# A change to a kernel

A Trainium2 kernel in raw Bass. Each change is traced through the code before it is run; then its result is given, and at the end why.

## The inputs

From the reference program:

~~~python
kernel_name = 'mk_cond_resid_d4_seqx_r4_4c448d'
~~~

The reference program's inputs, by name, type and shape:

~~~text
x: float32 [4, 512, 256]
itok_B_0_8: int32 [4]
itok_B_0_7: int32 [4]
itok_B_0_2: int32 [4]
L0_cond_W1: float32 [10, 256, 64]
L0_cond_b1: float32 [10, 64]
L0_cond_W2: float32 [10, 64, 256]
L0_cond_b2: float32 [10, 256]
L0_cond_gamma: float32 [10, 256]
L0_cond_beta: float32 [10, 256]
L1_cond_weight: float32 [8, 256, 256]
L1_cond_bias: float32 [8, 256]
L2_cond_expert_wi: float32 [4, 256, 1024]
L2_cond_expert_wo: float32 [4, 1024, 256]
L2_cond_share_wi: float32 [3, 256, 1024]
L2_cond_share_wo: float32 [3, 1024, 256]
L2_cond_gate_vecs: float32 [3, 4]
L2_cond_gate_w1: float32 [1024, 256]
L2_cond_gate_w2: float32 [256, 4]
L3_cond_W1: float32 [256, 64]
L3_cond_b1: float32 [64]
L3_cond_v: float32 [64]
~~~

## The kernel

This version passes the check below. Parts that the changes do not touch are left out, as marked.

~~~python
from contextlib import ExitStack
import concourse.bass as bass
from concourse import mybir
ALU = mybir.AluOpType
ACT = mybir.ActivationFunctionType
AX = mybir.AxisListType
F32 = mybir.dt.float32
F32R = mybir.dt.float32r
BF16 = mybir.dt.bfloat16
I32 = mybir.dt.int32
P = 128
NEG = -1e30
# ... lines 13 to 22 stand in the diff
    L1_weight, L1_bias,
    L2_expert_wi, L2_expert_wo, L2_share_wi, L2_share_wo, L2_gate_vecs, L2_gate_w1, L2_gate_w2,
    L3_W1, L3_b1, L3_v, out,
):
    B, S, D = x.shape
    KD = D // P
    R = S // P
    A = L0_W1.shape[2]
    F = L2_share_wi.shape[2]
    CH = F // P
    NETS = 2 + L2_share_wi.shape[0]
    NG = NETS - 1
    SLOTS = NETS * CH
    PAIRS = SLOTS // 2
    RING = 4
    AHEAD = RING - 1
    HALVES = 2 * NETS
    HP = CH // 4
    NT = L2_gate_vecs.shape[0]
# ... lines 42 to 56 stand in the diff
        def psum(name, shape):
            return ctx.enter_context(nc.psum_tensor(name, shape, F32))
        def sem(name):
            return ctx.enter_context(nc.semaphore(name))
        ident = sb("ident", [P, P])
# ... lines 62 to 66 left out
        half_pow = sb("half_pow", [P, R])
# ... lines 68 to 87 left out
        x_rows = sb("x_rows", [P, R, D])
        w1 = sb("w1", [P, KD, A])
        w1_hi = sb("w1_hi", [P, KD, A], F32R)
        w1_lo = sb("w1_lo", [P, KD, A], F32R)
        w2 = sb("w2", [A + 1, D])
        w2_hi = sb("w2_hi", [A + 1, D], F32R)
        w2_lo = sb("w2_lo", [A + 1, D], F32R)
        b1 = sb("b1", [A, 1])
        gamma = sb("gamma", [P, KD])
        beta = sb("beta", [P, KD])
        subj_w = sb("subj_w", [P, KD, D])
        subj_wT_hi = sb("subj_wT_hi", [P, KD, D], F32R)
        subj_wT_lo = sb("subj_wT_lo", [P, KD, D], F32R)
        subj_b = sb("subj_b", [P, KD])
        xbT = sb("xbT", [P, KD, S])
        hT = sb("hT", [A, S])
        hT_hi = sb("hT_hi", [A + 1, S], F32R)
        hT_lo = sb("hT_lo", [A + 1, S], F32R)
        norm = sb("norm", [P, R, D])
        stats = sb("stats", [P, R, 6])
        mean = sb("mean", [P, R])
        mean_gap = sb("mean_gap", [P, R])
        var_eps = sb("var_eps", [P, R])
        rstd = sb("rstd", [P, R])
        x1T = sb("x1T", [P, KD, S])
        next_x2T = sb("next_x2T", [P, KD, S])
        opT_hi = sb("opT_hi", [P, KD, S], F32R)
        opT_lo = sb("opT_lo", [P, KD, S], F32R)
        x2T_hi = sb("x2T_hi", [P, KD, S], F32R)
        x2T_lo = sb("x2T_lo", [P, KD, S], F32R)
        raw_wi = sb("raw_wi", [P, 2, KD, F // 2])
        raw_wo = sb("raw_wo", [P, 2, CH // 2, D])
# ... lines 120 to 151 left out
        rden_late = sb("rden_late", [P, R])
        out_rows = sb("out_rows", [P, R, D])
        ps_hid = psum("ps_hid", [P, 2, S])
# ... lines 155 to 161 stand in the diff
        par_step, par_exp_done, par_l2_ready = sem("par_step"), sem("par_exp_done"), sem("par_l2_ready")
        x2_hi_ready, x2_lo_ready = sem("x2_hi_ready"), sem("x2_lo_ready")
        w_hi_ready, w_lo_ready = sem("w_hi_ready"), sem("w_lo_ready")
# ... lines 165 to 175 stand in the diff
                                    "val_hi val_lo prefix suffix max1 max2 max3 "
                                    "arg0 arg1 arg2 phi0 plo0 phi1 phi2 plo2 phi3 plo3 "
                                    "den0 rden0 out0 out1 den1 rden1 out2 out3")
        c_pool = Steps(sem("c_pool"), "arg3 plo1")
        e_pe = Steps(sem("e_pe"), "gate_h logits rows0 att0 rows1 att1 score_row score_col out0 out1 out2 out3")
        e_act = Steps(sem("e_act"), "last0 gate_exp gated0 gated1 gated2 x3hi0 x3hi1 att0 rows0 att1 rows1 val_hi score_col max0 exp0 exp1 exp2 exp3 late0 late1 late2 late3")
        e_dve = Steps(sem("e_dve"), "par mask gate_h gate_max gate_rec gates comb0 comb1 comb2 comb3 last1 ones x3lo0 x3lo1 "
# ... lines 183 to 185 left out
        e_pool = Steps(sem("e_pool"), "comb0 comb1 comb2 val_lo arg3 plo1 late0 late1 late2 late3")
        block = ctx.enter_context(nc.Block())
        def f32(ap):
            return ap.bitcast(F32)
# ... lines 190 to 197 left out
        def rows_half(h):
            return slice(h * HS, (h + 1) * HS)
        def chunks(q, last):
            if not (last and q >= SLOTS - CH):
                return [(q // 2, q % 2, slice(0, S), slice(0, S))]
            pair, rows = PAIRS - CH // 2 + q % (CH // 2), rows_half(int(q > HALF0_END))
# ... lines 204 to 216 left out
        def _(sp):
            lang_row, subj_row, type_row = (a.rearrange("(o b) -> o b", o=1) for a in (lang_id, subj_id, type_id))
            def load_x(i):
                sp.dma_start(x_rows[:], x[bass.ds(i, 1)].rearrange("o (r p) d -> p (o r) d", p=P)).then_inc(x_in, 16)
# ... lines 221 to 233 left out
            def load_half(b, h, kind):
                slot, net, part = h % 2, h // 2, h % 2
                if not (isinstance(b, int) and b == 0 and h < 2):
                    sp.wait_ge(w_lo_ready, b * PAIRS + HP * (h - 1))
                cols = slice(part * (F // 2), (part + 1) * (F // 2))
                if net < 2:
                    e = bass.ds(kind + net, 1)
                    wi, wo = L2_expert_wi[e, :, cols], L2_expert_wo[e, cols]
                else:
                    wi, wo = L2_share_wi[net - 2:net - 1, :, cols], L2_share_wo[net - 2:net - 1, cols]
                sp.dma_start(raw_wi[:, slot], wi.rearrange("o (k p) f -> p (o k) f", p=P)).then_inc(raw_in[slot], 16)
                sp.dma_start(raw_wo[:, slot], wo.rearrange("o (c p) d -> p (o c) d", p=P)).then_inc(raw_in[slot], 16)
            def store(i, half, final=False):
                _, _, dve_s, _, n = c_steps(i, final)
                sp.wait_ge(dve_s.sem, dve_s.at(n, f"out{2 * half + 1}"))
                store_rows(i, half, out_rows)
            def store_rows(i, half, src):
                rows = slice(half * (S // 2), (half + 1) * (S // 2))
                sp.dma_start(out[bass.ds(i, 1), rows].rearrange("o (r p) d -> p (o r) d", p=P),
                             src[:, 2 * half:2 * half + 2]).then_inc(out_stored, 16)
# ... lines 254 to 268 stand in the diff
                batch(b, False, False)
            batch(B - 1, False, True)
            for half in range(2):
                sp.wait_ge(e_pool.sem, e_pool.at(0, f"late{2 * half + 1}"))
                store_rows(LATE, half, norm)
            for half in range(2):
                store(B - 1, half, True)
            sp.wait_ge(out_stored, 32 * B)
        @block.tensor
        def _(pe):
            mm = nc.tensor.matmul
            def product(dst, pairs, before_lo=None, before_last_hi=None):
                for t, (lh, ll, rh, _) in enumerate(pairs):
                    if before_last_hi and t == len(pairs) - 1:
                        pe.wait_ge(*before_last_hi)
                    mm(dst, ll, rh, start=(t == 0), stop=False)
                    mm(dst, lh, rh, start=False, stop=False)
                if before_lo:
                    pe.wait_ge(*before_lo)
# ... lines 288 to 299 stand in the diff
                        last = nc.tensor.transpose(ps_side[:, k, r * P:(r + 1) * P], x_rows[:, r, k * P:(k + 1) * P], ident[:])
                    last.then_inc(a_pe.sem, 1)
# ... lines 302 to 312 stand in the diff
                    pe.wait_ge(a_pool.sem, a_pool.at(i, "w1_lo"))
                    product(ps_side[0:A, 0], [(w1_hi[:, k], w1_lo[:, k], opT_hi[:, k], opT_lo[:, k]) for k in range(KD)],
                            (a_dve.sem, a_dve.at(i, "xlo1"))).then_inc(a_pe.sem, 1)
                if slot == A_SLOT["adapt"]:
                    for t in range(2):
                        if t == 0:
                            pe.wait_ge(a_pool.sem, a_pool.at(i, "w2_lo"))
# ... lines 320 to 330 stand in the diff
                    for r in range(R):
                        last = nc.tensor.transpose(ps_side[:, k, r * P:(r + 1) * P], norm[:, r, k * P:(k + 1) * P], ident[:])
                    last.then_inc(a_pe.sem, 1)
                if 0 <= slot - A_SLOT["y"] < KD:
                    o = slot - A_SLOT["y"]
                    pe.wait_ge(a_act.sem, a_act.at(i, "x1hi0"))
# ... lines 337 to 342 stand in the diff
            def nets_in_sbuf(i, nets):
                pe.wait_ge(evac_act, NG * i + nets)
                pe.wait_ge(evac_dve, NG * i + nets)
            def gate_terms(first_net, end_net):
                if first_net == 0:
                    pe.wait_ge(gate_in, 32)
                for o in range(KD):
                    for c in range(first_net * KD, end_net * KD):
                        last = mm(ps_side[:, 0, o:o + 1], gate_w1[:, c, o * P:(o + 1) * P], netT[:, c // KD, c % KD, 0:1],
# ... lines 352 to 428 left out
            def last_rows():
                for h in range(2):
# ... lines 431 to 434 left out
                    rows = rows_half(h)
                    if h == 0:
                        pooled((0,), LATE, "late", range(0, R // 2))
                    product(ps_hid[0:A, h, 0:HS], [(att_w_hi[:, k], att_w_lo[:, k], opT_hi[:, k, rows], opT_lo[:, k, rows]) for k in range(KD)],
                            (e_dve.sem, e_dve.at(0, f"x3lo{h}"))).then_inc(e_pe.sem, 1)
# ... lines 440 to 460 stand in the diff
                net, tiles, c = q // CH, chunks(q, True), q % (CH // 2)
                if q == SLOTS - CH:
                    pe.wait_ge(evac_act, NG * b + net - 2)
                    pe.wait_ge(evac_dve, NG * b + net - 2)
                w, half = tiles[0][0] % RING, int(q > HALF0_END)
                def term(wo, hid, n, k, start=False, stop=False):
                    return mm(ps_net[:, net % 2, half, k * HS:(k + 1) * HS], wo[:, w, n, k * P:(k + 1) * P], hid[:, q % 2, tiles[n][3]],
                              start=start, stop=stop, skip_group_check=True)
                pe.wait_ge(hid_hi_ready, b * SLOTS + q + 1)
# ... lines 470 to 473 left out
                pe.wait_ge(hid_lo_ready, b * SLOTS + q + 1)
# ... lines 475 to 478 left out
            def second_product(b, q, first, halved):
# ... lines 480 to 493 left out
                for k in range(KD):
                    cols = slice(k * P, (k + 1) * P)
# ... lines 496 to 498 left out
                for k in range(KD):
                    cols = slice(k * P, (k + 1) * P)
                    last = mm(ps_net[:, net % 2, k], wo_hi[:, w, q % 2, cols], hid_lo[:, q % 2], start=False, stop=(c == CH - 1))
                last.then_inc(net_chunk_done, 1)
            def batch(b, first, last):
                for q in range(SLOTS):
# ... lines 505 to 507 left out
                    if not last:
                        stage_a(q, b + 1, not first)
                    if q == (END_GATE_PART if last else GATE_PART):
                        if not last:
                            pe.wait_ge(a_dve.sem, a_dve.at(b + 1, "x2T0"))
# ... lines 513 to 515 left out
                        last_gates(q)
                    if q >= 1:
                        second_product(b, q - 1, first, last)
# ... lines 519 to 529 stand in the diff
            batch(B - 1, False, True)
            last_rows()
            for q in range(SLOTS):
                if q == C_SLOT["out"]:
                    late_pooled()
                    keep_warm(WARM_OUT, ps_side[:, 1])
                attention(q, B - 1, True)
        @block.scalar
        def _(act):
            fn = nc.scalar.activation
            def stage_a(slot, i, after_c):
                if 0 <= slot - A_SLOT["xT"] < KD:
                    k = slot - A_SLOT["xT"]
                    act.wait_ge(a_pe.sem, a_pe.at(i, f"xT{k}"))
                    if after_c:
                        act.wait_ge(c_pe.sem, c_pe.at(i - 2, "att"))
                    fn(opT_hi[:, k], ps_side[:, k], ACT.Copy).then_inc(a_act.sem, 1)
                if slot == A_SLOT["hid"]:
                    act.wait_ge(a_pe.sem, a_pe.at(i, "hid"))
                    fn(hT[:], ps_side[0:A, 0], ACT.Relu, bias=b1[:]).then_inc(a_act.sem, 1)
                if slot == A_SLOT["subj_w"]:
                    act.wait_ge(a_pe.sem, a_pe.at(i, "subj_wT"))
                    fn(subj_wT_hi[:].rearrange("p k d -> p (k d)"), ps_side[:, 1], ACT.Copy).then_inc(a_act.sem, 1)
                if 0 <= slot - A_SLOT["x1_hi"] < KD:
                    k = slot - A_SLOT["x1_hi"]
                    act.wait_ge(a_dve.sem, a_dve.at(i, f"x1T{k}"))
                    fn(opT_hi[:, k], x1T[:, k], ACT.Copy).then_inc(a_act.sem, 1)
# ... lines 557 to 612 left out
            def split_weights(b, p, free):
                w, half = p % RING, p // HP
                act.wait_ge(raw_in[half % 2], 32 * ((HALVES // 2) * b + half // 2 + 1))
                if free:
                    act.wait_ge(net_chunk_done, b * SLOTS + 2 * (p - RING) + 2)
                c = slice((p % HP) * 2 * P, (p % HP + 1) * 2 * P)
                fn(wi_hi[:, w], raw_wi[:, half % 2, :, c], ACT.Copy)
                fn(wo_hi[:, w], raw_wo[:, half % 2, 2 * (p % HP):2 * (p % HP) + 2], ACT.Copy).then_inc(w_hi_ready, 1)
            def split_x2(b):
                for k in range(KD):
                    act.wait_ge(a_dve.sem, a_dve.at(b, f"x2T{k}"))
                    fn(x2T_hi[:, k], next_x2T[:, k], ACT.Copy).then_inc(x2_hi_ready, 1)
# ... lines 625 to 635 left out
            def batch(b, first, last):
                for q in range(SLOTS):
# ... lines 638 to 641 left out
                    if first and q == 0:
                        act.wait_ge(par_step, 2)
                        fn(gate_prob[:], gate_prob[:], ACT.Exp, scale=1.0 / GATE_TEMP).then_inc(par_exp_done, 1)
# ... lines 645 to 647 left out
                    elif p is not None:
                        split_weights(b + 1, p - PAIRS, True)
                    if not first and not (last and q >= C_SLOT["out"]):
                        stage_c(q, b - 1)
                    if not last:
                        stage_a(q, b + 1, not first)
                    if q % CH == 0 and q >= CH:
                        evacuate(b, q // CH - 1)
                    if last:
                        last_gates(q)
                if not last:
# ... lines 659 to 666 stand in the diff
            with nc.allow_non_contiguous_dma(reason="two vectors, one element to a partition"):
                act.dma_start(att_b[:], L3_b1.rearrange("(a o) -> a o", o=1)).then_inc(small_in, 16)
                act.dma_start(att_v[:], L3_v.rearrange("(a o) -> a o", o=1)).then_inc(small_in, 16)
# ... lines 670 to 680 stand in the diff
            batch(B - 1, False, True)
            last_rows()
            for q in range(SLOTS):
                attention(q, B - 1, True)
            for t in range(R):
                act.wait_ge(e_dve.sem, e_dve.at(0, "late_rden"))
                fn(norm[:, t], out_bank(t, "late")[:, 0:D], ACT.Copy, scale=rden_late[:, t:t + 1]).then_inc(e_act.sem, 1)
        @block.vector
        def _(dve):
            v = nc.vector
            def stage_a(slot, i):
                def here(name):
                    dve.wait_ge(a_dve.sem, a_dve.at(i, name))
                if slot == A_SLOT["xT"]:
                    dve.wait_ge(w1_in, 32 * (i + 1))
# ... lines 696 to 700 left out
                if slot == A_SLOT["xT"] + 1:
                    dve.wait_ge(a_in, 64 * (i + 1))
                    v.tensor_copy(w2_hi[:], w2[:]).then_inc(a_dve.sem, 1)
                if slot == A_SLOT["hid"]:
                    dve.wait_ge(a_act.sem, a_act.at(i, "hid"))
                    v.tensor_copy(hT_hi[0:A], hT[:]).then_inc(a_dve.sem, 1)
                    here("hid_hi")
                    v.tensor_tensor(hT_lo[0:A], hT[:], f32(hT_hi[0:A]), ALU.subtract).then_inc(a_dve.sem, 1)
                if slot == A_SLOT["subj_w"]:
                    dve.wait_ge(a_act.sem, a_act.at(i, "subj_w_hi"))
                    v.tensor_tensor(subj_wT_lo[:].rearrange("p k d -> p (k d)"), ps_side[:, 1],
                                    f32(subj_wT_hi[:].rearrange("p k d -> p (k d)")), ALU.subtract).then_inc(a_dve.sem, 1)
                if slot == A_SLOT["adapt"]:
                    for t in range(2):
                        dve.wait_ge(a_pe.sem, a_pe.at(i, f"adapt{t}"))
                        rows = slice(2 * t, 2 * t + 2)
                        v.tensor_tensor(norm[:, rows].rearrange("p r d -> p (r d)"), ps_side[:, t],
# ... lines 718 to 736 stand in the diff
                        v.scalar_tensor_tensor(out=xbT[:, k], in0=f32(opT_hi[:, k]), scalar=beta[:, k:k + 1], in1=f32(opT_lo[:, k]),
                                               op0=ALU.add, op1=ALU.add).then_inc(a_dve.sem, 1)
                if slot == A_SLOT["norm"]:
                    dve.wait_ge(a_pool.sem, a_pool.at(i, "rstd"))
                    for r in range(R):
                        last = v.tensor_scalar(norm[:, r], norm[:, r], mean[:, r:r + 1], rstd[:, r:r + 1], ALU.subtract, ALU.mult)
                    last.then_inc(a_dve.sem, 1)
                if 0 <= slot - A_SLOT["normT"] < KD:
                    k = slot - A_SLOT["normT"]
                    dve.wait_ge(a_pe.sem, a_pe.at(i, f"normT{k}"))
                    here(f"xb{k}")
                    v.scalar_tensor_tensor(out=x1T[:, k], in0=ps_side[:, k], scalar=gamma[:, k:k + 1], in1=xbT[:, k],
                                           op0=ALU.mult, op1=ALU.add).then_inc(a_dve.sem, 1)
# ... lines 750 to 809 left out
            def stage_c(slot, i):
                def here(name):
                    dve.wait_ge(c_dve.sem, c_dve.at(i, name))
# ... lines 813 to 836 left out
            def attention(slot, i, final):
# ... lines 838 to 840 left out
                def here(name):
                    dve.wait_ge(dve_s.sem, dve_s.at(m, name))
# ... lines 843 to 872 left out
            def output(n, i, mode):
                pe_s, _, dve_s, _, m = c_steps(i, mode == "final")
                par_c, x3_c, _, _ = c_buffers(mode == "final")
                tiles = (2 * n, 2 * n + 1)
# ... lines 877 to 891 left out
            def parameters(slot):
                par_v = par[:].rearrange("p (b n) -> p b n", n=NPAR)
                if slot == 0:
                    dve.wait_ge(small_in, 64)
                    link(v.tensor_reduce(gv_max[:], gate_vecs[:].rearrange("p (t e) -> p t e", e=NE), AX.X, ALU.max))
                    for t in range(NT):
                        ins = v.tensor_scalar(gate_prob[:, t * NE:(t + 1) * NE], gate_vecs[:, t * NE:(t + 1) * NE], gv_max[:, t:t + 1], None, ALU.subtract)
                    link(ins)
                if slot == 1:
# ... lines 901 to 903 left out
                    for t in range(NT):
                        ins = v.tensor_scalar(gate_prob[:, t * NE:(t + 1) * NE], gate_prob[:, t * NE:(t + 1) * NE],
                                              gv_sum[:, t:t + 1], None, ALU.mult)
                    link(ins)
                if slot == 2:
                    dve.wait_ge(types_in, 16)
                    link(v.tensor_copy(type_bc[:], type_bc_i[:]))
                    for t in range(NT):
                        ins = v.tensor_scalar(onehot[:, :, t], type_bc[:], float(t), None, ALU.is_equal)
                    link(ins)
                if slot == 3:
                    for e in range(2):
                        diag = gate_prob[:, e:e + (NT - 1) * (NE + 1) + 1:NE + 1]
                        for t in range(NT):
                            ins = v.tensor_scalar(pick[:, :, t], onehot[:, :, t], diag[:, t:t + 1], None, ALU.mult)
                        link(ins)
                        link(v.tensor_reduce(par_v[:, :, e:e + 1], pick[:], AX.X, ALU.add))
                if slot == 4:
                    v.tensor_tensor(par_v[:, :, 2], onehot[:, :, 1], onehot[:, :, 0], ALU.subtract)
                    for t in range(NT):
                        ins = v.tensor_scalar(par_v[:, :, 3 + t], onehot[:, :, t], -NEG, NEG, ALU.mult, ALU.add)
                    link(ins)
                if slot in (5, 6):
                    dve.wait_ge(rel_ready, 1)
                    for r in (2 * (slot - 5), 2 * (slot - 5) + 1):
                        cnt = par_v[:, :, 6 + r]
# ... lines 930 to 935 stand in the diff
                    v.tensor_tensor(x2T_lo[:, k], next_x2T[:, k], f32(x2T_hi[:, k]), ALU.subtract).then_inc(x2_lo_ready, 1)
            def evacuate(b, net):
                dve.wait_ge(net_chunk_done, b * SLOTS + (net + 1) * CH)
                if net == 1:
                    dve.wait_ge(evac_act, NG * b + 1)
                    both = netT[:, 0].rearrange("p k s -> p (k s)")
                    v.scalar_tensor_tensor(out=both, in0=ps_net[:, 1].rearrange("p k s -> p (k s)"), scalar=par_l2[:, 1:2], in1=both,
                                           op0=ALU.mult, op1=ALU.add).then_inc(evac_dve, 1)
                if net >= 2:
                    v.tensor_copy(netT[:, net - 1, 1], ps_net[:, net % 2, 1]).then_inc(evac_dve, 1)
            def batch(b, first, last):
                for q in range(SLOTS):
                    dve.wait_ge(hid_hi_ready, b * SLOTS + q + 1)
                    v.scalar_tensor_tensor(out=hid_lo[:, q % 2], in0=ps_hid[:, q % 2], scalar=0.0, in1=f32(hid_hi[:, q % 2]),
                                           op0=ALU.max, op1=ALU.subtract).then_inc(hid_lo_ready, 1)
# ... lines 951 to 963 left out
                if not last:
                    split_x2(b + 1)
                    evacuate(b, NETS - 1)
            v.memset(zeros[:], 0.0).then_inc(zeros_ready, 1)
# ... lines 968 to 971 left out
            v.memset(f32(hT_hi[A:A + 1]), 1.0)
            v.memset(f32(hT_lo[A:A + 1]), 0.0)
# ... lines 974 to 982 stand in the diff
            batch(B - 1, False, True)
            last_rows()
            for q in range(SLOTS):
# ... lines 986 to 993 left out
        def _(pool):
            g = nc.gpsimd
            def stage_a(slot, i):
                if slot == A_SLOT["xT"]:
                    pool.wait_ge(a_dve.sem, a_dve.at(i, "w1_hi"))
                    g.tensor_tensor(w1_lo[:], w1[:], f32(w1_hi[:]), ALU.subtract).then_inc(a_pool.sem, 1)
                    pool.wait_ge(a_dve.sem, a_dve.at(i, "w2_hi"))
                    g.tensor_tensor(w2_lo[:], w2[:], f32(w2_hi[:]), ALU.subtract).then_inc(a_pool.sem, 1)
                if slot == A_SLOT["stats"]:
                    pool.wait_ge(a_dve.sem, a_dve.at(i, "var_eps"))
                    g.tensor_tensor(rstd[:], var_eps[:], half_pow[:], ALU.pow).then_inc(a_pool.sem, 1)
# ... lines 1005 to 1024 left out
            def split_weights(b, p):
                w, half = p % RING, p // HP
                pool.wait_ge(w_hi_ready, b * PAIRS + p + 1)
                c = slice((p % HP) * 2 * P, (p % HP + 1) * 2 * P)
                t = slice(2 * (p % HP), 2 * (p % HP) + 2)
                g.tensor_tensor(wi_lo[:, w], raw_wi[:, half % 2, :, c], f32(wi_hi[:, w]), ALU.subtract)
                g.tensor_tensor(wo_lo[:, w], raw_wo[:, half % 2, t], f32(wo_hi[:, w]), ALU.subtract).then_inc(w_lo_ready, 1)
            def batch(b, first, last):
                for q in range(SLOTS):
# ... lines 1034 to 1040 left out
                    if not last:
                        stage_a(q, b + 1)
                    if q == (END_BASE if last else A_SLOT["base"]):
                        pool.wait_ge(x2_lo_ready, KD * (b + 1))
                        if not first:
                            pool.wait_ge(c_pe.sem, c_pe.at(b - 1, "rows1"))
                        g.tensor_tensor(x3T[:], f32(x2T_hi[:]), f32(x2T_lo[:]), ALU.add).then_inc(base_ready, 1)
            g.memset(ident[:], 0.0).then_inc(const_ready, 1)
            pool.wait_ge(const_ready, 1)
            g.affine_select(out=ident[:], in_=ident[:], compare_op=ALU.not_equal, fill=1.0, base=0,
                            pattern=[[-1, P]], channel_multiplier=1).then_inc(const_ready, 1)
# ... lines 1052 to 1061 stand in the diff
            pool.wait_ge(att_w_ready, 1)
            g.tensor_tensor(att_w_lo[:], att_w[:], f32(att_w_hi[:]), ALU.subtract).then_inc(att_w_ready, 1)
            rel = prob[:].bitcast(I32)
            g.iota(rel, pattern=[[-P, R], [1, S]], base=0, channel_multiplier=-1).then_inc(const_ready, 1)
            pool.wait_ge(const_ready, 4)
            g.tensor_scalar(jcol[:, 0], jcol_i[:], 1.0, None, ALU.add)
            g.tensor_scalar(jcol[:, 1], jcol_i[:], -1.0, float(S), ALU.mult, ALU.add)
# ... lines 1069 to 1101 left out
~~~

## The check

Each version is built for the chip and then run in the instruction-level simulator with its race detector on. The run must end, and the outputs must be finite and agree with the reference within bounds. A version can fail by a data race, a semaphore race, a deadlock, NaN or inf, wrong values, a read of memory that it has not written, or a refusal by the build. The simulator fills memory that was never written with NaN and refuses most reads of bytes that still belong to an earlier tile. The race detector takes semaphore waits and drains, with what follows from them, as order. Queue order serves between TensorE's matmuls and transposes, except in the row-tile case below; on another engine it does not order a compute instruction's write after an earlier compute instruction's read, whatever the distance. It also counts as data races, when nothing orders them, two engines on one PSUM bank and 32-partition quadrant, reads included; two matmuls from different row tiles of one tiling mode into one bank and quadrant; and two Pool instructions in which different Q7 cores both read or both write the same 16 partitions, the cores being counted from each operand's start partition. A wait on an engine's compute instruction covers its earlier compute instructions. Most reads of SBUF or PSUM bytes last written under another tensor's name are refused, padding included.

## Change 1, to the kernel above

~~~diff
--- before.py
+++ after.py
@@ -13,10 +13,10 @@
 LN_EPS = 1e-5
 GATE_TEMP = 0.1
 class Steps:
-    def __init__(self, sem, names):
-        self.sem, self.names = sem, names.split()
+    def __init__(self, sem, names, first=0):
+        self.sem, self.names, self.first = sem, names.split(), first
     def at(self, i, name):
-        return i * len(self.names) + (self.names.index(name) + 1)
+        return i * len(self.names) + (self.names.index(name) + 1 - self.first * len(self.names))
 def cond_resid_program(
     nc, x, lang_id, subj_id, type_id,
     L0_W1, L0_b1, L0_W2, L0_b2, L0_gamma, L0_beta,
@@ -42,15 +42,13 @@
     NE = L2_gate_vecs.shape[1]
     assert PAIRS % RING == 0 and HALVES % 2 == 0 and HP == 2
     A_SLOT = dict(xT=22, hid=24, subj_w=25, adapt=26, stats=27, xb=28, norm=28, normT=30, x1_hi=31, x1_lo=33, y=34, base=37)
-    PRE_SPLIT = (A_SLOT["stats"] + 1, A_SLOT["normT"] - 1, A_SLOT["normT"])
     GATE_PART = 38
     C_SLOT = dict(gate=1, logits=2, gates=3, comb=3, x3_split=5, rows=6, val=8, att=8, scores=10, prefix=11, suffix=12,
                   max=13, arg=14, exp=14, prob_hi=15, prob_lo=15, out=20)
     HS = S // 2
     HALF0_END = SLOTS - CH // 2 - 1
     END_BASE, END_GATE_PART, END_GATE = SLOTS // 2 + 2, HALF0_END, HALF0_END + 2
-    WARM_A = {A_SLOT["xT"]: 10, A_SLOT["hid"]: 5, A_SLOT["normT"]: 27}
-    WARM_OUT = 8
+    WARM_XT, WARM_HID, WARM_ADAPT, WARM_NORM, WARM_Y, WARM_OUT = 10, 4, 4, 18, 4, 8
     with ExitStack() as ctx:
         def sb(name, shape, dt=F32):
             return ctx.enter_context(nc.sbuf_tensor(name, shape, dt))
@@ -155,7 +153,7 @@
         ps_net = psum("ps_net", [P, 2, KD, S])
         ps_side = psum("ps_side", [P, 2, S])
         types_in, small_in, gate_in = sem("types_in"), sem("small_in"), sem("gate_in")
-        x_in, w1_in, a_in, subj_in, out_stored = sem("x_in"), sem("w1_in"), sem("a_in"), sem("subj_in"), sem("out_stored")
+        x0_in, x_in, w1_in, a_in, subj_in, out_stored = sem("x0_in"), sem("x_in"), sem("w1_in"), sem("a_in"), sem("subj_in"), sem("out_stored")
         raw_in = [sem("raw_in0"), sem("raw_in1")]
         zeros_ready, const_ready, const_step, rel_ready, att_w_ready = (
             sem("zeros_ready"), sem("const_ready"), sem("const_step"), sem("rel_ready"), sem("att_w_ready"))
@@ -165,11 +163,16 @@
         hid_done, hid_hi_ready, hid_lo_ready = sem("hid_done"), sem("hid_hi_ready"), sem("hid_lo_ready")
         net_chunk_done = sem("net_chunk_done")
         evac_act, evac_dve, base_ready = sem("evac_act"), sem("evac_dve"), sem("base_ready")
-        a_pe = Steps(sem("a_pe"), "xT0 xT1 hid subj_wT adapt0 adapt1 normT0 normT1 y0 y1")
-        a_act = Steps(sem("a_act"), "xhi0 xhi1 hid subj_w_hi x1hi0 x1hi1")
+        a_pe = Steps(sem("a_pe"), "xT0 xT1 hid subj_wT adapt0 adapt1 normT0 normT1 y0 y1", 1)
+        a_act = Steps(sem("a_act"), "xhi0 xhi1 hid subj_w_hi x1hi0 x1hi1", 1)
         a_dve = Steps(sem("a_dve"), "w1_hi xlo0 xlo1 w2_hi hid_hi hid_lo subj_w_lo sum0 sum1 stats sums mean var_eps "
-                                    "xb0 xb1 norm x1T0 x1T1 x1lo0 x1lo1 x2T0 x2T1")
-        a_pool = Steps(sem("a_pool"), "w1_lo w2_lo rstd")
+                                    "xb0 xb1 norm x1T0 x1T1 x1lo0 x1lo1 x2T0 x2T1", 1)
+        a_pool = Steps(sem("a_pool"), "w1_lo w2_lo rstd", 1)
+        p_pe = Steps(sem("p_pe"), "xT0 xT1 hid0 hid1 subj_wT adapt0 adapt1 normT0 normT1 y0 y1")
+        p_act = Steps(sem("p_act"), "xhi0 xhi1 hid0 hid1 subj_w_hi x1hi0 x1hi1")
+        p_dve = Steps(sem("p_dve"), "w1_hi xlo0 xlo1 w2_hi hhi0 hlo0 hhi1 hlo1 sum0 stats0 sums0 mean0 var_eps0 sum1 subj_w_lo "
+                                    "stats1 sums1 mean1 var_eps1 norm0 xb0 x1T0 norm1 x1lo0 xb1 x1T1 x1lo1 x2T0 x2T1")
+        p_pool = Steps(sem("p_pool"), "w1_lo w2_lo rstd0 rstd1")
         c_pe = Steps(sem("c_pe"), "gate_h logits rows0 rows1 att score_row score_col out0 out1 out2 out3")
         c_act = Steps(sem("c_act"), "gate_exp x3hi0 x3hi1 rows0 rows1 att score_col max0 exp0 exp1 exp2 exp3")
         c_dve = Steps(sem("c_dve"), "par mask gate_h gate_max gate_rec gates comb00 comb10 comb01 comb11 comb02 comb12 comb03 comb13 x3lo0 x3lo1 "
@@ -254,15 +257,21 @@
             def batch(b, first, last):
                 kind = sp.value_load(type_row[0:1, bass.ds(b, 1)], min_val=0, max_val=NT - 1)
                 for h in range(HALVES):
-                    load_half(b, h, kind)
+                    if not (first and h == 0):
+                        load_half(b, h, kind)
                     if h == 4 and not last:
-                        sp.wait_ge(a_dve.sem, a_dve.at(b, "x2T1"))
+                        if first:
+                            sp.wait_ge(p_dve.sem, p_dve.at(0, "x2T1"))
+                        else:
+                            sp.wait_ge(a_dve.sem, a_dve.at(b, "x2T1"))
                         load_x(b + 1)
                         load_params(b + 1)
                     if h == 8 and not first and not last:
                         for half in range(2):
                             store(b - 1, half)
-            load_x(0)
+            for h in range(2):
+                rows = slice(h * R // 2, (h + 1) * R // 2)
+                sp.dma_start(x_rows[:, rows], x[0:1, rows_half(h)].rearrange("o (r p) d -> p (o r) d", p=P)).then_inc(x0_in, 16)
             load_params(0)
             batch(0, True, False)
             with sp.Fori(1, B - 1) as b:
@@ -288,12 +297,29 @@
                 for t, (lh, _, _, rl) in enumerate(pairs):
                     last = mm(dst, lh, rl, start=False, stop=(t == len(pairs) - 1))
                 return last
+            def transpose_half(bank, src, h):
+                for k in range(KD):
+                    for r in range(R // 2):
+                        c = k * HS + r * P
+                        last = nc.tensor.transpose(bank[:, c:c + P], src[:, h * R // 2 + r, k * P:(k + 1) * P], ident[:])
+                return last
+            def transpose_subj(bank):
+                for k in range(KD):
+                    for o in range(KD):
+                        c = k * D + o * P
+                        last = nc.tensor.transpose(bank[:, c:c + P], subj_w[:, o, k * P:(k + 1) * P], ident[:])
+                return last
+            def adapt_half(bank, h):
+                for r in (2 * h, 2 * h + 1):
+                    c = slice((r % 2) * D, (r % 2 + 1) * D)
+                    rows = slice(r * P, (r + 1) * P)
+                    last = product(bank[:, c], [(hT_hi[:, rows], hT_lo[:, rows], w2_hi[:], w2_lo[:])])
+                return last
             def stage_a(slot, i, after_c):
                 if 0 <= slot - A_SLOT["xT"] < KD:
                     k = slot - A_SLOT["xT"]
                     if k == 0:
-                        pe.wait_ge(x_in, 16 * (i + 1))
-                        pe.wait_ge(const_ready, 2)
+                        pe.wait_ge(x_in, 16 * i)
                     if after_c:
                         pe.wait_ge(c_dve.sem, c_dve.at(i - 2, "out3"))
                     for r in range(R):
@@ -302,11 +328,7 @@
                 if slot == A_SLOT["subj_w"]:
                     pe.wait_ge(subj_in, 32 * (i + 1))
                     pe.wait_ge(a_dve.sem, a_dve.at(i, "xlo1"))
-                    for k in range(KD):
-                        for o in range(KD):
-                            c = k * D + o * P
-                            last = nc.tensor.transpose(ps_side[:, 1, c:c + P], subj_w[:, o, k * P:(k + 1) * P], ident[:])
-                    last.then_inc(a_pe.sem, 1)
+                    transpose_subj(ps_side[:, 1]).then_inc(a_pe.sem, 1)
                 if slot == A_SLOT["hid"]:
                     pe.wait_ge(a_act.sem, a_act.at(i, "xhi1"))
                     pe.wait_ge(a_dve.sem, a_dve.at(i, "xlo0"))
@@ -320,11 +342,7 @@
                             pe.wait_ge(a_dve.sem, a_dve.at(i, "hid_lo"))
                         else:
                             pe.wait_ge(a_dve.sem, a_dve.at(i, "subj_w_lo"))
-                        for r in (2 * t, 2 * t + 1):
-                            c = slice((r % 2) * D, (r % 2 + 1) * D)
-                            rows = slice(r * P, (r + 1) * P)
-                            last = product(ps_side[:, t, c], [(hT_hi[:, rows], hT_lo[:, rows], w2_hi[:], w2_lo[:])])
-                        last.then_inc(a_pe.sem, 1)
+                        adapt_half(ps_side[:, t], t).then_inc(a_pe.sem, 1)
                 if 0 <= slot - A_SLOT["normT"] < KD:
                     k = slot - A_SLOT["normT"]
                     pe.wait_ge(a_dve.sem, a_dve.at(i, "norm"))
@@ -337,6 +355,43 @@
                     product(ps_side[:, o], [(subj_wT_hi[:, k, o * P:(o + 1) * P], subj_wT_lo[:, k, o * P:(o + 1) * P],
                                              opT_hi[:, k], opT_lo[:, k]) for k in range(KD)],
                             (a_dve.sem, a_dve.at(i, "x1lo1")), (a_act.sem, a_act.at(i, "x1hi1"))).then_inc(a_pe.sem, 1)
+            def prologue():
+                warm = ps_net[:, 1, 1]
+                pe.wait_ge(zeros_ready, 1)
+                keep_warm(WARM_XT, warm)
+                pe.wait_ge(const_ready, 2)
+                for h in range(2):
+                    pe.wait_ge(x0_in, 16 * (h + 1))
+                    transpose_half(ps_side[:, h], x_rows, h).then_inc(p_pe.sem, 1)
+                keep_warm(WARM_HID, warm)
+                for h in range(2):
+                    rows = rows_half(h)
+                    pe.wait_ge(p_act.sem, p_act.at(0, f"xhi{h}"))
+                    pe.wait_ge(p_pool.sem, p_pool.at(0, "w1_lo"))
+                    product(ps_hid[0:A, h, 0:HS], [(w1_hi[:, k], w1_lo[:, k], opT_hi[:, k, rows], opT_lo[:, k, rows]) for k in range(KD)],
+                            (p_dve.sem, p_dve.at(0, f"xlo{h}"))).then_inc(p_pe.sem, 1)
+                pe.wait_ge(subj_in, 32)
+                transpose_subj(ps_net[:, 1, 0]).then_inc(p_pe.sem, 1)
+                keep_warm(WARM_ADAPT, warm)
+                for h in range(2):
+                    pe.wait_ge(p_pool.sem, p_pool.at(0, "w2_lo"))
+                    pe.wait_ge(p_dve.sem, p_dve.at(0, f"hlo{h}"))
+                    adapt_half(ps_net[:, 0, h], h).then_inc(p_pe.sem, 1)
+                keep_warm(WARM_NORM, warm)
+                for h in range(2):
+                    pe.wait_ge(p_dve.sem, p_dve.at(0, f"norm{h}"))
+                    transpose_half(ps_side[:, h], norm, h).then_inc(p_pe.sem, 1)
+                keep_warm(WARM_Y, warm)
+                for h in range(2):
+                    rows = rows_half(h)
+                    pe.wait_ge(p_act.sem, p_act.at(0, f"x1hi{h}"))
+                    pe.wait_ge(p_dve.sem, p_dve.at(0, "subj_w_lo"))
+                    for o in range(KD):
+                        cols = slice(o * P, (o + 1) * P)
+                        last = product(ps_hid[:, h, o * HS:(o + 1) * HS],
+                                       [(subj_wT_hi[:, k, cols], subj_wT_lo[:, k, cols], opT_hi[:, k, rows], opT_lo[:, k, rows]) for k in range(KD)],
+                                       (p_dve.sem, p_dve.at(0, f"x1lo{h}")))
+                    last.then_inc(p_pe.sem, 1)
             def keep_warm(n, bank):
                 for _ in range(n):
                     mm(bank, zeros[:, 0:P], zeros[:], start=True, stop=True)
@@ -440,21 +495,24 @@
                 pooled((0,), LATE, "late", range(R // 2, R))
             def first_product(b, q, first, halved):
                 tiles = chunks(q, halved)
+                by_rows = first and q == 0
+                if by_rows:
+                    tiles = [(0, 0, rows_half(h), rows_half(h)) for h in range(2)]
                 if len(tiles) == 2 or q % 2 == 0:
                     pe.wait_ge(w_lo_ready, b * PAIRS + tiles[0][0] + 1)
                 if not (first and q < 2):
                     pe.wait_ge(hid_lo_ready, b * SLOTS + q - 1)
-                for pair, n, rows, cols in tiles:
+                for t, (pair, n, rows, cols) in enumerate(tiles):
                     w, c = pair % RING, slice(n * P, (n + 1) * P)
                     dst = ps_hid[:, q % 2, cols]
                     for k in range(KD):
                         if q == 0:
-                            pe.wait_ge(x2_hi_ready, KD * b + k + 1)
+                            pe.wait_ge(x2_hi_ready, KD * b + (t if by_rows else k) + 1)
                         mm(dst, wi_lo[:, w, k, c], x2T_hi[:, k, rows], start=(k == 0), stop=False)
                         mm(dst, wi_hi[:, w, k, c], x2T_hi[:, k, rows], start=False, stop=False)
                     for k in range(KD):
                         if q == 0:
-                            pe.wait_ge(x2_lo_ready, KD * b + k + 1)
+                            pe.wait_ge(x2_lo_ready, KD * b + (t if by_rows else k) + 1)
                         last = mm(dst, wi_hi[:, w, k, c], x2T_lo[:, k, rows], start=False, stop=(k == KD - 1))
                 last.then_inc(hid_done, 1)
             def second_product_halved(b, q):
@@ -519,11 +577,7 @@
                     if last and q == END_GATE:
                         last_gates(q + 1)
                 second_product(b, SLOTS - 1, first, last)
-            for q in range(SLOTS):
-                if q in WARM_A:
-                    pe.wait_ge(zeros_ready, 1)
-                    keep_warm(WARM_A[q], ps_net[:, 0, 0])
-                stage_a(q, 0, False)
+            prologue()
             batch(0, True, False)
             with pe.Fori(1, B - 1) as b:
                 batch(b, False, False)
@@ -659,8 +713,20 @@
                     act.wait_ge(base_ready, b + 1)
                     split_x2(b + 1)
                     evacuate(b, NETS - 1)
-            for q in range(A_SLOT["adapt"]):
-                stage_a(q, 0, False)
+            def halves(bank):
+                return bank.rearrange("p (k s) -> p k s", k=KD)
+            kind = act.value_load(type_id.rearrange("(o b) -> o b", o=1)[0:1, 0:1], min_val=0, max_val=NT - 1)
+            for h in range(2):
+                act.wait_ge(p_pe.sem, p_pe.at(0, f"xT{h}"))
+                fn(opT_hi[:, :, rows_half(h)], halves(ps_side[:, h]), ACT.Copy).then_inc(p_act.sem, 1)
+            e, cols = bass.ds(kind, 1), slice(0, F // 2)
+            act.dma_start(raw_wi[:, 0], L2_expert_wi[e, :, cols].rearrange("o (k p) f -> p (o k) f", p=P)).then_inc(raw_in[0], 16)
+            act.dma_start(raw_wo[:, 0], L2_expert_wo[e, cols].rearrange("o (c p) d -> p (o c) d", p=P)).then_inc(raw_in[0], 16)
+            for h in range(2):
+                act.wait_ge(p_pe.sem, p_pe.at(0, f"hid{h}"))
+                fn(hT[:, rows_half(h)], ps_hid[0:A, h, 0:HS], ACT.Relu, bias=b1[:]).then_inc(p_act.sem, 1)
+            act.wait_ge(p_pe.sem, p_pe.at(0, "subj_wT"))
+            fn(subj_wT_hi[:].rearrange("p k d -> p (k d)"), ps_net[:, 1, 0], ACT.Copy).then_inc(p_act.sem, 1)
             act.wait_ge(subj_in, 32)
             act.dma_start(type_bc_i[:], type_id.rearrange("(o b) -> o b", o=1).to_broadcast([P, B])).then_inc(types_in, 16)
             act.dma_start(gate_vecs[:], L2_gate_vecs.rearrange("(o t) e -> o (t e)", o=1).to_broadcast([P, NT * NE])).then_inc(small_in, 16)
@@ -670,11 +736,15 @@
             act.dma_start(att_w[:], L3_W1.rearrange("(k p) a -> p k a", p=P)).then_inc(small_in, 16)
             act.dma_start(gate_w2[:], L2_gate_w2.rearrange("(k p) g -> p k g", p=P)).then_inc(gate_in, 16)
             act.dma_start(gate_w1[:], L2_gate_w1.rearrange("(c p) d -> p c d", p=P)).then_inc(gate_in, 16)
-            for q in range(A_SLOT["adapt"], SLOTS):
-                stage_a(q, 0, False)
-                if q in PRE_SPLIT:
-                    split_weights(0, PRE_SPLIT.index(q), False)
-            split_x2(0)
+            split_weights(0, 0, False)
+            split_weights(0, 1, False)
+            for h in range(2):
+                act.wait_ge(p_dve.sem, p_dve.at(0, f"x1T{h}"))
+                fn(opT_hi[:, :, rows_half(h)], x1T[:, :, rows_half(h)], ACT.Copy).then_inc(p_act.sem, 1)
+            for h in range(2):
+                act.wait_ge(p_dve.sem, p_dve.at(0, f"x2T{h}"))
+                fn(x2T_hi[:, :, rows_half(h)], next_x2T[:, :, rows_half(h)], ACT.Copy).then_inc(x2_hi_ready, 1)
+            split_weights(0, 2, False)
             batch(0, True, False)
             with act.Fori(1, B - 1) as b:
                 batch(b, False, False)
@@ -718,19 +788,7 @@
                                         x_rows[:, rows].rearrange("p r d -> p (r d)"), ALU.add).then_inc(a_dve.sem, 1)
                 if slot == A_SLOT["stats"]:
                     here("sum1")
-                    for r in range(R):
-                        last = v.bn_stats(stats[:, r], norm[:, r])
-                    last.then_inc(a_dve.sem, 1)
-                    here("stats")
-                    v.tensor_tensor(mean[:], stats[:, :, 1], stats[:, :, 4], ALU.add)
-                    v.tensor_tensor(mean_gap[:], stats[:, :, 1], stats[:, :, 4], ALU.subtract)
-                    v.tensor_tensor(var_eps[:], stats[:, :, 2], stats[:, :, 5], ALU.add).then_inc(a_dve.sem, 1)
-                    here("sums")
-                    v.tensor_scalar(mean[:], mean[:], 0.5, None, ALU.mult)
-                    v.scalar_tensor_tensor(out=mean_gap[:], in0=mean_gap[:], scalar=0.25, in1=mean_gap[:], op0=ALU.mult, op1=ALU.mult)
-                    v.tensor_scalar(var_eps[:], var_eps[:], 1.0 / D, LN_EPS, ALU.mult, ALU.add).then_inc(a_dve.sem, 1)
-                    here("mean")
-                    v.tensor_tensor(var_eps[:], var_eps[:], mean_gap[:], ALU.add).then_inc(a_dve.sem, 1)
+                    norm_steps(slice(0, R), here, lambda ins: ins.then_inc(a_dve.sem, 1))
                 if slot == A_SLOT["xb"]:
                     here("xlo1")
                     for k in range(KD):
@@ -930,6 +988,96 @@
                         link(v.tensor_scalar(cnt, onehot[:, :, 0], jcol[:, 0, r:r + 1], None, ALU.mult))
                         link(v.scalar_tensor_tensor(out=cnt, in0=onehot[:, :, 1], scalar=jcol[:, 1, r:r + 1], in1=cnt, op0=ALU.mult, op1=ALU.add))
                         link(v.scalar_tensor_tensor(out=cnt, in0=onehot[:, :, 2], scalar=float(S - 1), in1=cnt, op0=ALU.mult, op1=ALU.add))
+            def norm_steps(rows, here, done):
+                for r in range(rows.start, rows.stop):
+                    last = v.bn_stats(stats[:, r], norm[:, r])
+                done(last)
+                here("stats")
+                v.tensor_tensor(mean[:, rows], stats[:, rows, 1], stats[:, rows, 4], ALU.add)
+                v.tensor_tensor(mean_gap[:, rows], stats[:, rows, 1], stats[:, rows, 4], ALU.subtract)
+                done(v.tensor_tensor(var_eps[:, rows], stats[:, rows, 2], stats[:, rows, 5], ALU.add))
+                here("sums")
+                v.tensor_scalar(mean[:, rows], mean[:, rows], 0.5, None, ALU.mult)
+                v.scalar_tensor_tensor(out=mean_gap[:, rows], in0=mean_gap[:, rows], scalar=0.25, in1=mean_gap[:, rows], op0=ALU.mult, op1=ALU.mult)
+                done(v.tensor_scalar(var_eps[:, rows], var_eps[:, rows], 1.0 / D, LN_EPS, ALU.mult, ALU.add))
+                here("mean")
+                done(v.tensor_tensor(var_eps[:, rows], var_eps[:, rows], mean_gap[:, rows], ALU.add))
+            def prologue():
+                def here(name):
+                    dve.wait_ge(p_dve.sem, p_dve.at(0, name))
+                def done(ins):
+                    ins.then_inc(p_dve.sem, 1)
+                def halves(bank):
+                    return bank.rearrange("p (k s) -> p k s", k=KD)
+                def add_x(h):
+                    dve.wait_ge(p_pe.sem, p_pe.at(0, f"adapt{h}"))
+                    t = slice(2 * h, 2 * h + 2)
+                    done(v.tensor_tensor(norm[:, t].rearrange("p r d -> p (r d)"), ps_net[:, 0, h], x_rows[:, t].rearrange("p r d -> p (r d)"), ALU.add))
+                    here(f"sum{h}")
+                def statistics(h):
+                    norm_steps(slice(2 * h, 2 * h + 2), lambda name: here(f"{name}{h}"), done)
+                def normalise(h):
+                    dve.wait_ge(p_pool.sem, p_pool.at(0, f"rstd{h}"))
+                    for r in (2 * h, 2 * h + 1):
+                        last = v.tensor_scalar(norm[:, r], norm[:, r], mean[:, r:r + 1], rstd[:, r:r + 1], ALU.subtract, ALU.mult)
+                    done(last)
+                def shift(h):
+                    for k in range(KD):
+                        last = v.scalar_tensor_tensor(out=xbT[:, k, rows_half(h)], in0=f32(opT_hi[:, k, rows_half(h)]), scalar=beta[:, k:k + 1],
+                                                      in1=f32(opT_lo[:, k, rows_half(h)]), op0=ALU.add, op1=ALU.add)
+                    done(last)
+                def add_norm(h):
+                    dve.wait_ge(p_pe.sem, p_pe.at(0, f"normT{h}"))
+                    here(f"xb{h}")
+                    for k in range(KD):
+                        last = v.scalar_tensor_tensor(out=x1T[:, k, rows_half(h)], in0=halves(ps_side[:, h])[:, k], scalar=gamma[:, k:k + 1],
+                                                      in1=xbT[:, k, rows_half(h)], op0=ALU.mult, op1=ALU.add)
+                    done(last)
+                def x1_lo(h):
+                    rows = rows_half(h)
+                    dve.wait_ge(p_act.sem, p_act.at(0, f"x1hi{h}"))
+                    done(v.tensor_tensor(opT_lo[:, :, rows], x1T[:, :, rows], f32(opT_hi[:, :, rows]), ALU.subtract))
+                def add_y(h):
+                    dve.wait_ge(p_pe.sem, p_pe.at(0, f"y{h}"))
+                    for k in range(KD):
+                        last = v.scalar_tensor_tensor(out=next_x2T[:, k, rows_half(h)], in0=halves(ps_hid[:, h])[:, k], scalar=subj_b[:, k:k + 1],
+                                                      in1=x1T[:, k, rows_half(h)], op0=ALU.add, op1=ALU.add)
+                    done(last)
+                def x2_lo(h):
+                    rows = rows_half(h)
+                    dve.wait_ge(x2_hi_ready, h + 1)
+                    v.tensor_tensor(x2T_lo[:, :, rows], next_x2T[:, :, rows], f32(x2T_hi[:, :, rows]), ALU.subtract).then_inc(x2_lo_ready, 1)
+                dve.wait_ge(w1_in, 32)
+                done(v.tensor_copy(w1_hi[:], w1[:]))
+                for h in range(2):
+                    dve.wait_ge(p_act.sem, p_act.at(0, f"xhi{h}"))
+                    done(v.tensor_tensor(opT_lo[:, :, rows_half(h)], halves(ps_side[:, h]), f32(opT_hi[:, :, rows_half(h)]), ALU.subtract))
+                dve.wait_ge(a_in, 64)
+                done(v.tensor_copy(w2_hi[:], w2[:]))
+                for h in range(2):
+                    rows = rows_half(h)
+                    dve.wait_ge(p_act.sem, p_act.at(0, f"hid{h}"))
+                    done(v.tensor_copy(hT_hi[0:A, rows], hT[:, rows]))
+                    here(f"hhi{h}")
+                    done(v.tensor_tensor(hT_lo[0:A, rows], hT[:, rows], f32(hT_hi[0:A, rows]), ALU.subtract))
+                add_x(0)
+                statistics(0)
+                add_x(1)
+                dve.wait_ge(p_act.sem, p_act.at(0, "subj_w_hi"))
+                done(v.tensor_tensor(subj_wT_lo[:].rearrange("p k d -> p (k d)"), ps_net[:, 1, 0], f32(subj_wT_hi[:].rearrange("p k d -> p (k d)")), ALU.subtract))
+                statistics(1)
+                normalise(0)
+                shift(0)
+                add_norm(0)
+                normalise(1)
+                x1_lo(0)
+                shift(1)
+                add_norm(1)
+                x1_lo(1)
+                add_y(0)
+                x2_lo(0)
+                add_y(1)
+                x2_lo(1)
             def split_x2(b):
                 for k in range(KD):
                     dve.wait_ge(x2_hi_ready, KD * b + k + 1)
@@ -974,9 +1122,7 @@
             v.memset(f32(val_hi[:, :, D:VW]), 1.0)
             v.memset(f32(val_lo[:, :, D:VW]), 0.0).then_inc(const_step, 1)
             dve.wait_ge(const_step, 1)
-            for q in range(SLOTS):
-                stage_a(q, 0)
-            split_x2(0)
+            prologue()
             batch(0, True, False)
             with dve.Fori(1, B - 1) as b:
                 batch(b, False, False)
@@ -1052,10 +1198,16 @@
             g.memset(half_pow[:], -0.5)
             g.iota(jcol_i[:], pattern=[[P, R]], base=0, channel_multiplier=1).then_inc(const_ready, 1)
             pool.wait_ge(const_ready, 3)
-            for q in range(SLOTS):
-                stage_a(q, 0)
-                if q in PRE_SPLIT:
-                    split_weights(0, PRE_SPLIT.index(q))
+            pool.wait_ge(p_dve.sem, p_dve.at(0, "w1_hi"))
+            g.tensor_tensor(w1_lo[:], w1[:], f32(w1_hi[:]), ALU.subtract).then_inc(p_pool.sem, 1)
+            pool.wait_ge(p_dve.sem, p_dve.at(0, "w2_hi"))
+            g.tensor_tensor(w2_lo[:], w2[:], f32(w2_hi[:]), ALU.subtract).then_inc(p_pool.sem, 1)
+            for h in range(2):
+                rows = slice(2 * h, 2 * h + 2)
+                pool.wait_ge(p_dve.sem, p_dve.at(0, f"var_eps{h}"))
+                g.tensor_tensor(rstd[:, rows], var_eps[:, rows], half_pow[:, rows], ALU.pow).then_inc(p_pool.sem, 1)
+            for p in range(AHEAD):
+                split_weights(0, p)
             pool.wait_ge(small_in, 64)
             g.tensor_copy(att_v_bc[:], att_v[:].to_broadcast([A, P]))
             g.tensor_copy(att_w_hi[:], att_w[:]).then_inc(att_w_ready, 1)
~~~

### Trace

1. Hunks in order.
 - `Steps` gains `first`, which subtracts `first * len(names)`.
 - `PRE_SPLIT` and `WARM_A` go; scalar `WARM_*` counts arrive.
 - Semaphore `x0_in` is added. The `a_*` steps get `first=1`, and `p_pe`, `p_act`, `p_dve`, `p_pool` are new.
 - SP: the batch-0 half 0 load is skipped; the h == 4 wait uses `p_dve` when first; x row 0 arrives as two DMAs on `x0_in`.
 - PE: helpers, `x_in` wait of `16 * i`, `prologue()` over `ps_side`, `ps_hid`, `ps_net`; `first_product` by row halves at q = 0.
 - ACT: prologue by halves, and the first raw half loaded from its own queue into `raw_wi[:, 0]`, `raw_wo[:, 0]`.
 - DVE: `norm_steps`, `prologue()`.
 - Pool: `w1_lo`, `w2_lo`, `rstd` halves, then three weight splits.

2. `Steps.at` with first=1: `at(1, "xT0")` for `a_pe` is 10 + 1 - 10 = 1, and `at(2, "xT0")` is 11. Stage a first runs for i = 1, in batch 0, so counts start at 0 correctly. `x_in`: i = 1 waits 16, the first `load_x(1)`. The weight semaphores keep `32 * (i + 1)`, since `load_params(0)` still increments them. Closed.

3. Is `x0_in` a sound handshake? SP issues, with no wait between:
 `sp.dma_start(x_rows[:, rows], x[0:1, rows_half(h)]...).then_inc(x0_in, 16)` for h = 0, then h = 1. Slices: h = 0 fills row blocks 0 and 1, h = 1 blocks 2 and 3. Both DMAs count on one semaphore and both are in flight.
 PE: `pe.wait_ge(x0_in, 16 * (h + 1))`, so 16 before the first `transpose_half(ps_side[:, 0], x_rows, 0)`, then 32. The value 16 is an intermediate one of a total of 32. The Trainium skill's DMA page says each participating engine posts its own +1, completion is not FIFO per issuing engine, and with two DMAs in flight on one semaphore the wait for the first can be filled by the second's increments. So ≥ 16 can be met by increments of the h = 1 load while blocks 0 and 1 are incomplete. Nothing else orders the first load before the transposes: `zeros_ready` comes from DVE's memset, `const_ready` from Pool, and neither waits for x. Being on the SP queue does not order completion. This is a wait that different increments can meet.
 The printed waits on other shared DMA semaphores take the full total issued so far: `w1_in` 32, `subj_in` 32, `a_in` 64, `small_in` 64, `gate_in` 32, 32 per slot for `raw_in`, and `32 * B` for `out_stored`.

4. Does `raw_in[0]` have the same trouble with two issuing queues? ACT issues two DMAs, total 32; ACT then waits `32 * 1`. SP's next load into slot 0 is h = 2, which waits `w_lo_ready` ≥ 2. That follows Pool's splits, which follow ACT's, which follow the 32. No second-load increment can precede. SP's h = 1 goes to `raw_in[1]`. Closed.

5. Step order on DVE. Issue: w1_hi, xlo0, xlo1, w2_hi, hhi0, hlo0, hhi1, hlo1; `add_x(0)` sum0; four of `statistics(0)`; sum1; subj_w_lo; four of `statistics(1)`; norm0, xb0, x1T0, norm1, x1lo0, xb1, x1T1, x1lo1, x2T0, x2T1. This matches the name list one for one. PE: xT0 xT1 hid0 hid1 subj_wT adapt0 adapt1 normT0 normT1 y0 y1 matches. ACT (seven) and Pool (four) match as well.

6. PSUM banks (S = 512, KD = 2 and R = 4, as the bank views imply). `ps_side[:, h]`: ACT reads after `xT{h}`, DVE after `xhi{h}`, and PE rewrites after `norm{h}`, later on DVE than `xlo{h}`. `ps_hid[:, h]`: ACT reads hid, and PE writes y after `x1hi{h}`, later on ACT. `ps_net[:, 1, 0]`: ACT, then DVE after `subj_w_hi`. `ps_net[:, 0, h]`: only DVE reads, after `adapt{h}`. The warm bank `ps_net[:, 1, 1]` has no reader then. For q = 0, PE writes `ps_hid[:, 0]` after `x2_hi_ready` ≥ 1, after x2T0, so `add_y(0)` has read it; q = 1 follows the wait for 2, so `add_y(1)` is done with bank 1. The second tile's `start` clears bits only after the first tile's group has finished. Closed.

7. SBUF reuse. `opT_hi` half h is overwritten by ACT after `x1T{h}`, which covers DVE's `shift(h)` reads; ACT has also waited on `hid{h}`. `x1_lo(h)` waits `x1hi{h}`, so the old `opT_lo` reads are behind it. `normalise(h)` waits `rstd{h}`, which follows `var_eps{h}`, so `bn_stats` reads and `mean` are covered. SP's `load_x(1)` waits `x2T1`, past the last read of `x_rows`. Closed.

8. Deadlock? ACT needs raw half 0, which it issues itself after xT1; `x1hi0` comes after splits 0 and 1, neither of which needs PE. DVE's `x2_lo(0)` needs ACT past `x1T1`, already issued. Split 2 needs `raw_in[1]`, which SP issues without a wait. Pool reaches its splits after `rstd1`, which DVE feeds without the splits. No cycle appears.

9. Operands: row slices are legal views, `halves` splits 512 into 2 × 256, GpSimd touches SBUF only, and matmuls write PSUM. The SBUF tensors printed do not grow. The lines of `load_params` are left out, so which semaphore covers `b1` is not settled here.

10. Ranking: one fault, step 3. It needs no unusual schedule to exist: the first PE wait on x data has a threshold of 16, while two unordered increments of 16 can satisfy it. It would also permit a read of `x_rows` beside its DMA write, but the ambiguity sits in the wait itself, which comes first. The forecast is a semaphore race on `x0_in`, unless the detector takes the two SP DMAs as completing in order.

Verdict before the run: it fails with a semaphore race (chance of passing: 20 in 100).

### Result

The version failed with a semaphore race.

~~~text
SemaphoreRace: PE (I-498) waits for semaphore $103 x0_in >= 16, which can be met by SP (I-52) (incremented it to 16) and also by SP (I-53) (incremented it to 32): on hardware the wait may pass after either.
~~~

## Trying a fix

Step 3 found this fault: PE (I-498) waits for `x0_in` >= 16, met by SP (I-52) or by SP (I-53), the two unordered half loads. Each half needs its own semaphore; ordering the loads instead would serialise what the change splits.

~~~diff
--- before.py
+++ after.py
@@ -154,5 +154,6 @@
         ps_side = psum("ps_side", [P, 2, S])
         types_in, small_in, gate_in = sem("types_in"), sem("small_in"), sem("gate_in")
-        x0_in, x_in, w1_in, a_in, subj_in, out_stored = sem("x0_in"), sem("x_in"), sem("w1_in"), sem("a_in"), sem("subj_in"), sem("out_stored")
+        x0_in = [sem("x0_in0"), sem("x0_in1")]
+        x_in, w1_in, a_in, subj_in, out_stored = sem("x_in"), sem("w1_in"), sem("a_in"), sem("subj_in"), sem("out_stored")
         raw_in = [sem("raw_in0"), sem("raw_in1")]
         zeros_ready, const_ready, const_step, rel_ready, att_w_ready = (
@@ -272,5 +273,5 @@
             for h in range(2):
                 rows = slice(h * R // 2, (h + 1) * R // 2)
-                sp.dma_start(x_rows[:, rows], x[0:1, rows_half(h)].rearrange("o (r p) d -> p (o r) d", p=P)).then_inc(x0_in, 16)
+                sp.dma_start(x_rows[:, rows], x[0:1, rows_half(h)].rearrange("o (r p) d -> p (o r) d", p=P)).then_inc(x0_in[h], 16)
             load_params(0)
             batch(0, True, False)
@@ -362,5 +363,5 @@
                 pe.wait_ge(const_ready, 2)
                 for h in range(2):
-                    pe.wait_ge(x0_in, 16 * (h + 1))
+                    pe.wait_ge(x0_in[h], 16)
                     transpose_half(ps_side[:, h], x_rows, h).then_inc(p_pe.sem, 1)
                 keep_warm(WARM_HID, warm)
~~~

Each semaphore now receives one increment of 16, so each PE wait can be met only by the load of its own half, and the first transposes still need no data of the second. The patch uses one more semaphore. The larger risk is a fault later in the prologue or in a left-out line that the first message hid; steps 4 to 8 of the trace found none. Chance of passing: 85 in 100.

The patched version passed the check.

The run confirms that one semaphore per half removes the ambiguous wait and that no second fault stood behind it in the simulator; the patched version was not run on a chip. The patch cures the fault: each PE wait has a single producer. It adds no order between the two half loads, so they may still overlap, and the first transposes can start once the first half has landed. It costs one more semaphore, and the printed lines show no other place to mend.

## Why change 1 failed

The deciding rule is the message's, and the Trainium skill's DMA page states it too: with two DMAs in flight on one semaphore, the later one's early engine completions can fill the count before the earlier one has landed.

Before the change, one `load_x(0)` raised `x_in` to the full total that PE awaited, and the next load followed `x2T1`.

A chip could be harmed: the first transposes could read row blocks 0 and 1 partly unwritten.

The trace in hindsight. The forecast of the trace was right, and step 3 decided it. The result settles the doubt at the end of step 10, whether the detector would take the two SP DMAs as completing in order: it does not. Step 4's contrast holds, since `raw_in[0]` is waited for at the full 32 before the next load into that slot can be issued. Step 2 rested on `load_params`, and step 9 left `b1` open for the same reason, its lines being left out. Step 6 took S = 512 from the bank views. The trace named no second fault, and the patched version passes with the places of steps 4 to 9 as they were. One detail needs correcting: step 2's `32 * (i + 1)` fits `w1_in` and `subj_in`, but `a_in`, which DVE waits for before it copies `w2`, keeps `64 * (i + 1)`.

To carry over. When one load is split into several DMAs so that a consumer can start on the first part, check that each part has its own semaphore, or that every wait takes the full total in flight; issue order on one queue does not make an intermediate count mean the first part.
